# A change to a kernel

A Trainium2 kernel in raw Bass. Each change is traced through the code before it is run; then its result is given, and at the end why.

## The inputs

From the reference program:

~~~python
kernel_name = 'mk_adaln_ffn_d1_seqx_r4_1088e7'
~~~

The reference program's inputs, by name, type and shape:

~~~text
x: float32 [64, 64, 512]
itok_B_0_7: int32 [64]
L0_cond_weights: float32 [8, 64, 64]
L0_ffn_gate_w: float32 [8, 512]
L0_ffn_expert_fc1: float32 [8, 352, 512]
L0_ffn_expert_fc2: float32 [8, 352, 512]
L0_ffn_expert_proj: float32 [8, 512, 352]
L0_ffn_shared_fc1: float32 [1408, 512]
L0_ffn_shared_fc2: float32 [1408, 512]
L0_ffn_shared_proj: float32 [512, 1408]
L0_ffn_shared_gate_w: float32 [1, 512]
~~~

## The kernel

This version passes the check below. Parts that the changes do not touch are left out, as marked.

~~~python
from contextlib import ExitStack
import concourse.bass as bass
from concourse import mybir
ALU = mybir.AluOpType
ACT = mybir.ActivationFunctionType
AX_X = mybir.AxisListType.X
F32 = mybir.dt.float32
F32R = mybir.dt.float32r
BF16 = mybir.dt.bfloat16
I32 = mybir.dt.int32
U32 = mybir.dt.uint32
P = 128
BATCH, CIN, C = 64, 64, 512
DOUT = 64
# ... lines 15 to 23 stand in the diff
FCH = [(0, 128), (128, 128), (256, 96)]
FS = 1408
SCH = FS // P
PARTS = [list(range(0, 5)), list(range(5, 11))]
REGION = [[0, 1, 2, 3, 4], [3, 4, 5, 0, 1, 2]]
EARLY = [2, 3]
BT = 4
BLOCKS = TILES // BT
BN = BT * P
TS = 256
# ... lines 34 to 40 stand in the diff
_at = 0
for _name, _n in (("ident", P), ("before", P), ("rev", E * TILES), ("col", P), ("pidx", 1),
                  ("choice_tile", CHOICES), ("thr", THR), ("xtile", XT)):
    CONST[_name] = (_at, _n)
    _at += _n
NCONST = _at
def build_program(nc, x, subj, cond_w, gates, ew12, ewp, sw12, swp, consts, out):
    xf_dram = nc.dram_tensor("xf_rows", (TOKENS, C), F32, kind="Internal").ap()
    xt_dram = nc.dram_tensor("xf_transposed", (TILES, P, C), F32, kind="Internal").ap()
# ... lines 50 to 54 left out
    with ctx:
        def sb(name, shape, dt):
            return ctx.enter_context(nc.sbuf_tensor(name, shape, dt))
        def sem(name):
            return ctx.enter_context(nc.semaphore(name))
        cst = sb("cst", [P, NCONST], F32)
        gate_w = sb("gate_w", [P, KC, E + 1], F32)
        subj_sb = sb("subj_sb", [1, BATCH], I32)
        before_bf = sb("before_bf", [P, P], BF16)
        ones_bf = sb("ones_bf", [P, P], BF16)
        col_bf = sb("col_bf", [P, P], BF16)
        ctile_bf = sb("ctile_bf", [P, CHOICES], BF16)
# ... lines 67 to 77 left out
        x_hi = sb("x_hi", [P, KC, BN], F32R)
        x_lo = sb("x_lo", [P, KC, BN], F32R)
# ... lines 80 to 91 left out
        xt = sb("xt", [P, 2, KC, P], F32)
        xt_in = sb("xt_in", [P, BT, C], F32)
        free_at = [0]
        def temp(*shape, dt=F32, parts=P):
            n = 1
            for d in shape:
                n *= d
            words = n if dt != BF16 else n // 2
            a = raw12[0:parts, free_at[0]:free_at[0] + words]
            free_at[0] += words
            assert free_at[0] <= 5632
            a = a if dt == F32 else a.bitcast(dt)
            names = "abc"[:len(shape)]
            return a if len(shape) == 1 else a.rearrange(
                f"p ({' '.join(names)}) -> p {' '.join(names)}", **dict(zip(names, shape)))
        top1, top2, tmp, rest, total, scan = (temp(E, TILES) for _ in range(6))
        both_bf = temp(E, TILES, dt=BF16)
        small = temp(8, TILES)
        cmp_thr = temp(E, THR)
        percnt = temp(8, E)
        cmp_tile = temp(XT, E - 1, parts=1)
        te_f = temp(XT, parts=1)
        posf = temp(CHOICES)
        hi_i = temp(CHOICES, dt=I32)
# ... lines 116 to 126 stand in the diff
        ident = const("ident")
# ... lines 128 to 137 stand in the diff
        frow_stored = [sem(f"frow_stored{i}") for i in range(4)]
        ft_done = sem("ft_done")
        fxt_stored = [sem(f"fxt_stored{i}") for i in range(2)]
        fxt_ready = sem("fxt_ready")
        routed = sem("routed")
        logits_kept = sem("logits_kept")
# ... lines 144 to 148 left out
        ranks_done = sem("ranks_done")
        ranks_kept = sem("ranks_kept")
        ids_ready = sem("ids_ready")
        ids_used = sem("ids_used")
        routing_done = sem("routing_done")
        class Ffn:
            def __init__(self, n):
# ... lines 156 to 158 left out
                self.rows_loaded = [sem(f"{n}_rows{i}") for i in range(2)]
                self.t_done = sem(f"{n}_t_done")
                self.x_hi = sem(f"{n}_x_hi")
                self.x_lo = sem(f"{n}_x_lo")
# ... lines 163 to 168 left out
                self.o_kept = sem(f"{n}_o_kept")
        shared = [Ffn("s0"), Ffn("s1")]
# ... lines 171 to 178 left out
        def at_least(eng, s, value):
            if not isinstance(value, int) or value > 0:
                eng.wait_ge(s, value)
        def all_xf_stored(eng):
            for u in range(4):
                eng.wait_ge(frow_stored[u], 16 * (TILES // 4))
# ... lines 185 to 203 left out
        def _(sp):
            def front_load(t, u):
                sp.dma_start(x_tiles[:, u, :], x_rows[bass.ds(t * P, P), :]).then_inc(fx_loaded[u], 16)
            def front_store(t, u):
                sp.wait_ge(frow_ready, t + 1)
                sp.dma_start(xf_dram[bass.ds(t * P, P), :], rows[:, u, :]).then_inc(frow_stored[u], 16)
            def front_store_xt(t, u):
# ... lines 211 to 218 stand in the diff
                front_store(t, k % 4)
            sp.dma_start(subj_sb[:, :], subj).then_inc(maps_in, 16)
# ... lines 221 to 228 stand in the diff
                f, ch = shared[n], PARTS[n][q]
                sp.dma_start(raw12[:, (q % 5) * 1024:(q % 5 + 1) * 1024], sw12[ch]).then_inc(f.raw_loaded[q], 16)
                sp.dma_start(rawp[:, q * 512:(q + 1) * 512], swp[ch]).then_inc(f.raw_loaded[q], 16)
            def load_xt(n, b):
                sp.dma_start(xt_in[:, :, :], xt_dram[bass.ds(b * BT, BT), :, :].rearrange("r p n -> p r n")
                             ).then_inc(shared[n].rows_loaded[0], 16)
# ... lines 235 to 237 left out
            def store_res(n, b):
                sp.wait_ge(row_summed[n], BT * (b + 1))
                sp.dma_start((part_dram, out_rows)[n][bass.ds(b * BN, BN), :].rearrange("(r p) c -> p r c", p=P),
                             res[:, :, :]).then_inc(res_stored[n], 16)
            def shared_step(n, b):
                sp.wait_ge(shared[n].x_lo, b + 1)
                load_xt(n, b + 1)
# ... lines 245 to 255 stand in the diff
                store_res(0, b)
# ... lines 257 to 285 stand in the diff
                sp.dma_start(raw12[:, u * 2816:(u + 1) * 2816], ew12[bass.ds(e, 1), :, :].rearrange("e p n -> (e p) n")
                             ).then_inc(ex.raw_loaded[u], 16)
                w = ewp[bass.ds(e, 1), :, :].rearrange("e f c -> (e f) c")
                sp.dma_start(rawp[:, u * 1536:u * 1536 + 1024].rearrange("p (k c) -> p k c", k=2),
                             w[0:256, :].rearrange("(k p) c -> p k c", p=P)).then_inc(ex.raw_loaded[u], 16)
                sp.dma_start(rawp[0:96, u * 1536 + 1024:(u + 1) * 1536], w[256:F, :]).then_inc(ex.raw_loaded[u], 16)
            sp.wait_ge(routing_done, 1)
# ... lines 293 to 299 stand in the diff
                sp.dma_start(slot_dram[bass.ds(i * TS, TS), :].rearrange("(r p) c -> p r c", p=P),
                             res[:, 2 * u:2 * u + 2, :]).then_inc(y_stored[u], 16)
# ... lines 302 to 305 left out
            with sp.Fori(0, (XT - 3) // 2) as it:
# ... lines 307 to 314 left out
            sp.wait_ge(shared[1].w_lo, 1)
            load_raw(1, 5)
            store_y(XT - 1, 0)
            sp.wait_ge(res_stored[0], 16 * BLOCKS)
# ... lines 319 to 323 left out
            sp.wait_ge(res_stored[1], 16 * BLOCKS)
        @block.gpsimd
        def _(pool):
# ... lines 327 to 343 left out
            def gather_rows(i, u):
# ... lines 345 to 347 left out
                for r in range(2):
                    s = 2 * u + r
                    pool.indirect_dma_start(rows[:, s, :], None, xf_dram,
                                            bass.IndirectOffsetOnAxis(idx_stage[:, s:s + 1].bitcast(U32), 0),
                                            ).then_inc(ex.rows_loaded[u], 16)
# ... lines 353 to 367 left out
            pool.wait_ge(ex.rows_loaded[0], 32 * ((XT + 1) // 2))
# ... lines 369 to 374 left out
        def _(pe):
            def front_map(t, k, bank, loads):
                pe.wait_ge(fx_loaded[k % 4], 16 * loads)
                pe.wait_ge(map_ready, 2 * (t + 1))
                pe.matmul(bank[:, :], wblk[:, k % 4, :], x_tiles[:, k % 4, :], start=True, stop=True).then_inc(cond_done, 1)
# ... lines 380 to 421 stand in the diff
                for k in ks:
                    m = pe.transpose(bank_t[r % 2][:, k * P:(k + 1) * P], source[:, k * P:(k + 1) * P], ident)
                if KC - 1 in ks:
                    m.then_inc(f.t_done, 1)
            def product(dst, stat, moving, first, last, small=None):
                (sh, sl), (mh, ml) = stat, moving
                for i, (a, m) in enumerate(((sh, mh), (sh, ml), (sl, mh))):
                    mm = pe.matmul(dst, a, m, start=(first and i == 0), stop=(last and i == 2))
# ... lines 430 to 447 stand in the diff
                    for h in range(2):
                        for k in range(KC):
                            a = REGION[n][j] * 1024 + k * 256 + h * P
                            m = product(bank_h[2 * (j % 2) + h][:, :], (w12_hi[:, a:a + P], w12_lo[:, a:a + P]),
                                        (x_hi[:, k, :], x_lo[:, k, :]), k == 0, k == KC - 1)
# ... lines 453 to 466 stand in the diff
                    pe.wait_ge(logits_kept, LEAD + SLOTS * b + 3)
                for j in range(chunks):
                    if r == 0:
                        pe.wait_ge(f.h_lo, b * chunks + j + 1)
                        if isinstance(b, int) and b == 0:
                            pe.wait_ge(f.w_lo, 2 * j + 2)
                    c = slice(r * P, (r + 1) * P)
                    w = slice(REGION[n][j] * 512, (REGION[n][j] + 1) * 512)
                    m = product(bank_o[r % 2][:, :], (h_hi[:, j, c], h_lo[:, j, c]),
                                (wp_hi[:, w], wp_lo[:, w]), j == 0, j == chunks - 1)
                    if j == chunks - 1:
                        m.then_inc(f.o_full, 1)
# ... lines 479 to 525 stand in the diff
            for r in range(BT):
                shared_row(0, BLOCKS - 1, r)
            def expert_stage1(i, u):
                pe.wait_ge(ex.x_lo, 2 * (i + 1))
                pe.wait_ge(ex.w_lo, PIECES * i + KC)
                for j, (f0, fn) in enumerate(FCH):
                    at_least(pe, ex.h_mul, 3 * (i - 1) + j + 1)
# ... lines 533 to 538 left out
            def expert_stage2(i, u, following):
                pe.wait_ge(ex.w_lo, PIECES * (i + 1))
                if isinstance(i, int) and i == 0:
                    pe.wait_ge(shared[0].o_kept, TILES)
# ... lines 543 to 558 left out
            def expert_step(i, it, u):
                expert_stage1(i, u)
                pe.wait_ge(ex.rows_loaded[1 - u], 32 * (it + 1 + u))
# ... lines 562 to 569 left out
            pe.wait_ge(ex.o_kept, 2 * XT)
# ... lines 571 to 574 left out
            for r in range(BT):
                shared_row(1, BLOCKS - 1, r)
        @block.scalar
        def _(act):
            copy = lambda o, i: nc.scalar.activation(o, i, ACT.Copy)
            def front_rows(t, k, bank, stores):
                act.wait_ge(cond_done, t + 1)
                if not (isinstance(stores, int) and stores == 0):
# ... lines 583 to 595 stand in the diff
                act.wait_ge(f.t_done, n + r + 1)
                copy(x_hi[:, :, r * P:(r + 1) * P], bank_t[r % 2][:, :].rearrange("p (k t) -> p k t", k=KC)
                     ).then_inc(f.x_hi, 1)
            def split_shared(n, q):
# ... lines 600 to 606 stand in the diff
                        split_shared(n, j + ahead)
# ... lines 608 to 640 stand in the diff
            def split_w(i, u, part):
                pieces = list(expert_pieces(u))
                for k in part:
                    raw, hi, _ = pieces[k]
                    copy(hi, raw).then_inc(ex.w_hi, 1)
            def w_waits(i, u, loads):
                act.wait_ge(ex.raw_loaded[u], 48 * loads)
                at_least(act, ex.o_full, 2 * (i - 1))
            def keep_y(i, u, it):
                for r in range(2):
# ... lines 651 to 653 left out
                    copy(res[:, 2 * u + r, :], bank_o[r][:, :]).then_inc(ex.o_kept, 1)
            def expert_gate(i, j):
                fn = FCH[j][1]
                act.wait_ge(ex.h_full, 3 * i + j + 1)
                nc.scalar.activation(g_sb[0:fn, j * TS:(j + 1) * TS], bank_h[j][0:fn, 0:TS], ACT.Silu).then_inc(ex.g_ready, 1)
# ... lines 659 to 671 left out
            act.wait_ge(shared[0].o_full, TILES)
            split_w(0, 0, range(KC, PIECES))
            act.wait_ge(res_stored[0], 16 * BLOCKS)
# ... lines 675 to 686 left out
            with act.Fori(1, BLOCKS - 1) as b:
                shared_step(1, b)
            gates(1, BLOCKS - 1)
        @block.vector
        def _(dve):
            steps = [0]
            def link(ins):
# ... lines 694 to 704 stand in the diff
                if not (isinstance(stores, int) and stores == 0):
                    dve.wait_ge(fxt_stored[k % 2], 16 * stores)
                nc.vector.tensor_copy(xt[:, k % 2, :, :], bank[:, :].rearrange("p (k t) -> p k t", k=KC)
                                      ).then_inc(fxt_ready, 1)
            def front_logits(t, bank):
# ... lines 710 to 728 stand in the diff
            def over_e(a):
                return a.rearrange("p e t -> p t e")
            def spread(a):
                return a.unsqueeze(1).to_broadcast([P, E, TILES])
            def flat(a):
                return a.rearrange("p e t -> p (e t)")
# ... lines 735 to 740 left out
            def route_first():
# ... lines 742 to 744 left out
            def route_second():
# ... lines 746 to 748 left out
                nc.vector.tensor_tensor(tmp[:, :, :], lg, spread(small[:, 0, :]), ALU.subtract).then_inc(shifted, 1)
            def route_weights():
                dve.wait_ge(exps, 2)
                link(nc.vector.tensor_reduce(small[:, 3, :], over_e(tmp[:, :, :]), AX_X, ALU.add))
                link(nc.vector.reciprocal(p_top[:, 0, :], small[:, 3, :]))
                link(nc.vector.tensor_tensor(p_top[:, 1, :], p_top[:, 0, :], small[:, 2, :], ALU.mult))
                link(nc.vector.memset(tmp[:, :, :], 0.0))
# ... lines 756 to 763 stand in the diff
                ends = scan[:, :, TILES - 1:TILES].rearrange("p e t -> p (e t)")
                link(nc.vector.tensor_copy(prev[:, 1:E], ends[:, 0:E - 1]))
                link(nc.vector.tensor_tensor(cnt, ends, prev, ALU.subtract))
                link(nc.vector.tensor_tensor(cmp_thr[:, :, :], cnt.unsqueeze(2).to_broadcast([P, E, THR]),
                                             const("thr").unsqueeze(1).to_broadcast([P, E, THR]), ALU.is_gt))
                link(nc.vector.tensor_reduce(tiles, cmp_thr[:, :, :], AX_X, ALU.add))
            def tile_experts():
# ... lines 771 to 779 left out
            def choice_slots():
# ... lines 781 to 783 left out
                for k, mask in enumerate((top1, top2)):
                    link(nc.vector.tensor_tensor(tmp[:, :, :], mask[:, :, :], total[:, :, :], ALU.mult))
                    link(nc.vector.tensor_reduce(posf[:, k * TILES:(k + 1) * TILES], over_e(tmp[:, :, :]), AX_X, ALU.add))
            def slot_places():
                slots = slot_of[:, :, :].rearrange("p k t -> p (k t)")
                link(nc.vector.tensor_copy(slots, posf[:, :]))
                nc.vector.tensor_scalar(hi_i[:, :], slots, 7, None, ALU.logical_shift_right)
                link(nc.vector.tensor_scalar(lo_i[:, :], slots, P - 1, None, ALU.bitwise_and))
# ... lines 792 to 811 stand in the diff
                g = slice(tok * width, (tok + 1) * width)
                dve.wait_ge(f.g_ready, n + 1)
                nc.vector.tensor_tensor(h_sb[0:fn, g], bank2, g_sb[0:fn, g], ALU.mult).then_inc(f.h_mul, 1)
# ... lines 815 to 817 left out
                nc.vector.tensor_tensor(h_lo[0:fn, j, 0:width], h_sb[0:fn, g], h_hi[0:fn, j, 0:width], ALU.subtract
                                        ).then_inc(f.h_lo, 1)
            def rest_x(f, n, r):
                dve.wait_ge(f.x_hi, n + 1)
                c = slice(r * P, (r + 1) * P)
                nc.vector.tensor_tensor(x_lo[:, :, c], bank_t[r % 2][:, :].rearrange("p (k t) -> p k t", k=KC),
                                        x_hi[:, :, c], ALU.subtract).then_inc(f.x_lo, 1)
            def split_shared(n, q):
                for k, (raw, hi, lo) in enumerate(shared_pieces(n, q)):
                    dve.wait_ge(shared[n].w_hi, 2 * q + k + 1)
                    nc.vector.tensor_tensor(lo, raw, hi, ALU.subtract).then_inc(shared[n].w_lo, 1)
            def rest_xt(n, b):
                dve.wait_ge(shared[n].x_hi, b + 1)
                nc.vector.tensor_tensor(x_lo[:, :, :].rearrange("p k (r t) -> p r k t", r=BT),
# ... lines 832 to 846 stand in the diff
            def row_sum(n, b, r):
                f, t = shared[n], b * BT + r
                dve.wait_ge(f.o_full, t + 1)
                nc.vector.scalar_tensor_tensor(out=res[:, r, :], in0=bank_o[r % 2][:, :], scalar=s_gate[:, bass.ds(t, 1)],
                                               in1=res[:, r, :], op0=ALU.mult, op1=ALU.add).then_inc(f.o_kept, 1)
                if n == 0:
                    return
                dve.wait_ge(f.o_kept, t + 1)
                dve.wait_ge(picked_in[r % 2], 32 * (b * 2 + r // 2 + 1))
                for k in range(2):
                    last = nc.vector.scalar_tensor_tensor(out=res[:, r, :], in0=picked[:, r % 2, k, :],
                                                          scalar=p_top[:, k, bass.ds(t, 1)],
                                                          in1=res[:, r, :], op0=ALU.mult, op1=ALU.add)
                    if k == 0:
# ... lines 861 to 898 stand in the diff
                for k in part:
                    raw, hi, lo = pieces[k]
                    dve.wait_ge(ex.w_hi, PIECES * i + k + 1)
                    nc.vector.tensor_tensor(lo, raw, hi, ALU.subtract).then_inc(ex.w_lo, 1)
            def expert_hidden(i, j):
                fn = FCH[j][1]
                hidden(ex, 3 * i + j, j, fn, TS, bank_h[j][0:fn, TS:2 * TS], j)
# ... lines 906 to 914 left out
            dve.wait_ge(res_loaded[0], 16 * BLOCKS)
# ... lines 916 to 932 left out
            dve.wait_ge(res_loaded[1], 16 * BLOCKS)
            for r in range(BT):
                row_sum(1, BLOCKS - 1, r)
def constants():
    import numpy as np
    c = {
# ... lines 939 to 941 left out
        "col": np.tile(np.arange(P), (P, 1)),
        "pidx": np.arange(P)[:, None],
        "choice_tile": np.tile(np.arange(CHOICES) % TILES, (P, 1)),
# ... lines 945 to 948 left out
def kernel(x, itok_B_0_7, L0_cond_weights, L0_ffn_gate_w, L0_ffn_expert_fc1, L0_ffn_expert_fc2, L0_ffn_expert_proj,
# ... lines 950 to 954 left out
    gates = np.concatenate([np.asarray(L0_ffn_gate_w), np.asarray(L0_ffn_shared_gate_w)], axis=0)
# ... lines 956 to 978 left out
~~~

## The check

Each version is built for the chip and then run in the instruction-level simulator with its race detector on. The run must end, and the outputs must be finite and agree with the reference within bounds. A version can fail by a data race, a semaphore race, a deadlock, NaN or inf, wrong values, a read of memory that it has not written, or a refusal by the build. The simulator fills memory that was never written with NaN and refuses most reads of bytes that still belong to an earlier tile. The race detector takes semaphore waits and drains, with what follows from them, as order. Queue order serves between TensorE's matmuls and transposes, except in the row-tile case below; on another engine it does not order a compute instruction's write after an earlier compute instruction's read, whatever the distance. It also counts as data races, when nothing orders them, two engines on one PSUM bank and 32-partition quadrant, reads included; two matmuls from different row tiles of one tiling mode into one bank and quadrant; and two Pool instructions in which different Q7 cores both read or both write the same 16 partitions, the cores being counted from each operand's start partition. A wait on an engine's compute instruction covers its earlier compute instructions. Most reads of SBUF or PSUM bytes last written under another tensor's name are refused, padding included.

## Change 1, to the kernel above

~~~diff
--- before.py
+++ after.py
@@ -15,9 +15,10 @@
 NSUB = 8
 TOKENS = BATCH * DOUT
 TILES = TOKENS // P
-LEAD = 8
+LEAD = 4
 SLOTS = 8
-FRONT_BLOCKS = (TILES - LEAD) // SLOTS
+FULL = (TILES - LEAD) // SLOTS
+LAST = (TILES - LEAD) % SLOTS
 KC = C // P
 E = 8
 F = 352
@@ -34,7 +35,7 @@
 XT = 2 * TOKENS // TS + E - 1
 HALVES = 2 * XT
 CHOICES = 2 * TILES
-GRP = 16
+GRP = 8
 THR = TOKENS // TS
 BIG = -3.0e38
 CONST = {}
@@ -116,11 +117,11 @@
         lo_i = temp(CHOICES, dt=I32)
         half_bf = temp(CHOICES, dt=BF16)
         lane_bf = temp(CHOICES, dt=BF16)
-        ids_bf = temp(GRP, 2, HALVES, dt=BF16)
+        ids_bf = [temp(GRP, 2, HALVES, dt=BF16) for _ in range(2)]
         tok_f = temp(HALVES)
         pick_bf = picked[:, :, :, :].rearrange("p a b c -> p (a b c)").bitcast(BF16)
-        is_lane = pick_bf[:, 0:GRP * P].rearrange("p (g n) -> p g n", g=GRP)
-        is_half = pick_bf[:, GRP * P:GRP * (P + HALVES)].rearrange("p (g n) -> p g n", g=GRP)
+        is_lane = pick_bf[:, 0:2 * GRP * P].rearrange("p (u g n) -> p u g n", u=2, g=GRP)
+        is_half = pick_bf[:, 2 * GRP * P:GRP * (2 * P + HALVES)].rearrange("p (g n) -> p g n", g=GRP)
         def const(name, parts=P):
             a, n = CONST[name]
             return cst[0:parts, a:a + n]
@@ -128,10 +129,14 @@
         bank_t = [ctx.enter_context(nc.psum_tensor(f"bank_t{i}", [P, 512], F32)) for i in range(2)]
         bank_o = [ctx.enter_context(nc.psum_tensor(f"bank_o{i}", [P, 512], F32)) for i in range(2)]
         bank_h = [ctx.enter_context(nc.psum_tensor(f"bank_h{i}", [P, 512], F32)) for i in range(4)]
+        lead_bank = bank_t + bank_o
         consts_in = sem("consts_in")
+        ident_in = sem("ident_in")
+        gate_w_in = sem("gate_w_in")
         fx_loaded = [sem(f"fx_loaded{i}") for i in range(4)]
         maps_in = sem("maps_in")
         map_zeroed = sem("map_zeroed")
+        lead_hi = sem("lead_hi")
         map_ready = sem("map_ready")
         cond_done = sem("cond_done")
         frow_ready = sem("frow_ready")
@@ -211,8 +216,13 @@
                 sp.wait_ge(fxt_ready, t + 1)
                 sp.dma_start(xt_dram[bass.ds(t, 1), :, :].rearrange("t p n -> (t p) n"),
                              xt[:, u, :, :].rearrange("p k t -> p (k t)")).then_inc(fxt_stored[u], 16)
-            def front_slot(t, k, load):
-                front_store_xt(t - 1, (k - 1) % 2)
+            def lead_store(t):
+                front_store(t, t)
+                sp.wait_ge(fxt_ready, t + 1)
+                sp.dma_start(xt_dram[t], xt_in[:, t, :]).then_inc(fxt_stored[t % 2], 16)
+            def front_slot(t, k, load, follows=True):
+                if follows:
+                    front_store_xt(t - 1, (k - 1) % 2)
                 if load:
                     sp.wait_ge(cond_done, t + 1)
                     front_load(t + 4, k % 4)
@@ -221,8 +231,7 @@
             for k in range(2):
                 sp.dma_start(maps[64 * k:64 * k + 64, :, :], cond_w.rearrange("s c d -> c s d")).then_inc(maps_in, 16)
             front_load(0, 0)
-            sp.dma_start(cst[:, :], consts).then_inc(consts_in, 16)
-            sp.dma_start(gate_w[:, :, :], gates).then_inc(consts_in, 16)
+            sp.dma_start(cst[:, 0:P], consts[:, 0:P]).then_inc(ident_in, 16)
             for t in range(1, 4):
                 front_load(t, t)
             def load_raw(n, q):
@@ -245,11 +254,14 @@
                 store_res(n, b)
                 sp.wait_ge(res_stored[n], 16 * (b + 1))
                 load_res(n, b + 1)
-            def front_step(b, loads):
+            def front_step(b):
+                first = isinstance(b, int) and b == 0
                 for k in range(SLOTS):
-                    front_slot(LEAD + SLOTS * b + k, k, k < loads)
-                    if k == 1:
+                    front_slot(LEAD + SLOTS * b + k, k, True, not first or k > 0)
+                    if k == (4 if first else 1):
                         sp.wait_ge(shared[0].x_lo, b + 1)
+                        if first:
+                            sp.wait_ge(routed, LEAD)
                         for u in range(2):
                             sp.wait_ge(fxt_stored[u], 16 * (2 * b + 4))
                         load_xt(0, b + 1)
@@ -257,29 +269,28 @@
                 sp.wait_ge(res_stored[0], 16 * (b + 1))
                 load_res(0, b + 1)
             load_raw(0, 0)
+            sp.dma_start(gate_w[:, :, :], gates).then_inc(gate_w_in, 16)
             for t in range(4):
-                if t:
-                    front_store_xt(t - 1, (t - 1) % 2)
                 sp.wait_ge(cond_done, t + 1)
                 front_load(t + 4, t)
-                front_store(t, t)
+                if t == 0:
+                    load_raw(0, 1)
+            load_raw(0, 2)
+            for t in range(LEAD):
+                lead_store(t)
+            load_raw(0, 3)
+            load_raw(0, 4)
             load_res(0, 0)
-            for t in range(4, LEAD):
-                front_slot(t, t, True)
-                if t == 4:
-                    for u in range(2):
-                        sp.wait_ge(fxt_stored[u], 32)
-                    load_xt(0, 0)
-                    load_raw(0, 1)
-            for q in range(2, len(PARTS[0])):
-                load_raw(0, q)
-            with sp.Fori(0, FRONT_BLOCKS - 1) as b:
-                front_step(b, SLOTS)
-            front_step(FRONT_BLOCKS - 1, SLOTS - 4)
+            sp.dma_start(cst[:, P:NCONST], consts[:, P:NCONST]).then_inc(consts_in, 16)
+            front_step(0)
+            with sp.Fori(1, FULL) as b:
+                front_step(b)
+            for k in range(LAST):
+                front_slot(LEAD + SLOTS * FULL + k, k, False)
             front_store_xt(TILES - 1, 1)
             for u in range(2):
                 sp.wait_ge(fxt_stored[u], 16 * (TILES // 2))
-            with sp.Fori(FRONT_BLOCKS, FRONT_BLOCKS + 3) as b:
+            with sp.Fori(FULL, BLOCKS - 1) as b:
                 shared_step(0, b)
             def load_expert(i, u):
                 e = sp.value_load(tile_expert[0:1, bass.ds(i, 1)], min_val=0, max_val=E - 1)
@@ -293,7 +304,6 @@
             sp.wait_ge(shared[0].w_lo, 2 * len(PARTS[0]))
             load_expert(0, 0)
             load_expert(1, 1)
-            shared_step(0, BLOCKS - 2)
             store_res(0, BLOCKS - 1)
             def store_y(i, u):
                 sp.wait_ge(ex.o_kept, 2 * (i + 1))
@@ -380,42 +390,41 @@
             def front_transpose(t, k, c, bank):
                 if c == 0:
                     pe.wait_ge(frow_ready, t + 1)
-                    at_least(pe, fxt_ready, t)
+                    if not (isinstance(t, int) and t < LEAD):
+                        pe.wait_ge(fxt_ready, t)
                 m = pe.transpose(bank[:, c * P:(c + 1) * P], rows[:, k % 4, c * P:(c + 1) * P], ident)
                 if c == KC - 1:
                     m.then_inc(ft_done, 1)
-            def front_route(t, k, c, bank):
+            def front_route(t, k, c, bank, source=None):
                 if c == 0:
                     pe.wait_ge(fxt_ready, t + 1)
-                    at_least(pe, logits_kept, t)
-                m = pe.matmul(bank[:, 0:E + 1], xt[:, k % 2, c, :], gate_w[:, c, :], start=(c == 0), stop=(c == KC - 1))
+                    if not (isinstance(t, int) and t < 2):
+                        pe.wait_ge(logits_kept, t)
+                m = pe.matmul(bank[:, 0:E + 1], xt[:, k % 2, c, :] if source is None else source, gate_w[:, c, :], start=(c == 0), stop=(c == KC - 1))
                 if c == KC - 1:
                     m.then_inc(routed, 1)
             for t in range(LEAD):
-                at_least(pe, frow_ready, t - 1)
-                front_map(t, t, bank_h[t % 2], t // 4 + 1)
-                if t == 1:
-                    pe.wait_ge(consts_in, 32)
+                front_map(t, t, bank_h[t], 1)
+            pe.wait_ge(ident_in, 16)
+            for t in range(LEAD):
                 for c in range(KC):
-                    if t >= 1:
-                        front_transpose(t - 1, t - 1, c, bank_t[(t - 1) % 2])
+                    front_transpose(t, t, c, lead_bank[t])
+            pe.wait_ge(gate_w_in, 16)
+            pe.wait_ge(frow_ready, LEAD)
+            for t in range(2):
                 for c in range(KC):
-                    if t >= 2:
-                        front_route(t - 2, t - 2, c, bank_o[t % 2])
-            def front_piece(b, k, c, bank):
+                    front_route(t, t, c, bank_h[2 + t], xt_in[:, t, c * P:(c + 1) * P])
+            def front_piece(b, k, c, bank, slots):
                 t = LEAD + SLOTS * b + k
-                front_transpose(t - 1, k - 1, c, bank_t[1])
-                front_route(t - 2, k - 2, c, bank)
+                lead = isinstance(b, int) and b == 0
+                if k <= slots and not (lead and k == 0):
+                    front_transpose(t - 1, k - 1, c, bank_t[1])
+                if k <= slots + 1:
+                    front_route(t - 2, k - 2, c, bank, xt_in[:, t - 2, c * P:(c + 1) * P] if lead and k < 2 else None)
             def front_slot_map(b, k):
                 t = LEAD + SLOTS * b + k
                 pe.wait_ge(frow_ready, t)
                 front_map(t, k, bank_t[0], 2 * b + (LEAD + k) // 4 + 1)
-            def last_piece(k, c):
-                if k == 0:
-                    front_transpose(TILES - 1, 3, c, bank_t[1])
-                    front_route(TILES - 2, 0, c, bank_o[1])
-                else:
-                    front_route(TILES - 1, 1, c, bank_o[1])
             def transpose_rows(f, n, r, source, ks=range(KC)):
                 if 0 in ks:
                     at_least(pe, f.x_lo, n + r - 1)
@@ -430,18 +439,16 @@
                     if small:
                         small(i)
                 return mm
-            def shared_stage1(n, b, between=None, front=False, last_front=False):
+            def shared_stage1(n, b, between=None, front=0):
                 f, chunks = shared[n], len(PARTS[n])
                 pe.wait_ge(f.x_lo, b + 1)
                 for j in range(chunks):
                     if isinstance(b, int) and b == 0:
                         pe.wait_ge(f.w_lo, 2 * j + 1)
-                    if front or last_front:
+                    if front:
                         if j == 0:
                             at_least(pe, f.o_kept, BT * b)
-                            if isinstance(b, int) and b == 0:
-                                pe.wait_ge(frow_ready, LEAD)
-                        if j == 1 and not (isinstance(b, int) and b == 0):
+                        if j == 1:
                             pe.wait_ge(logits_kept, LEAD + SLOTS * b - 2)
                     last = max(q for q in range(-2, j) if q % chunks % 2 == j % 2)
                     at_least(pe, f.h_mul, b * chunks + last + 1)
@@ -453,14 +460,12 @@
                             if h == 1 and k == KC - 1:
                                 m.then_inc(f.h_full, 1)
                             if h == 1 and front:
-                                front_piece(b, j, k, bank_o[1])
-                            if h == 1 and last_front and j < 2:
-                                last_piece(j, k)
-                    if front:
+                                front_piece(b, j, k, bank_o[1], front)
+                    if j < front:
                         front_slot_map(b, j)
                     if between:
                         between(j)
-            def shared_row(n, b, r, front=False):
+            def shared_row(n, b, r, front=0):
                 f, chunks = shared[n], len(PARTS[n])
                 at_least(pe, f.o_kept, b * BT + r - 1)
                 if front and r == 1:
@@ -479,47 +484,42 @@
                     if front and r < 3 and j >= 1:
                         if r == 0 and j == 1:
                             pe.wait_ge(f.h_mul, b * chunks + chunks - 1)
-                        front_piece(b, chunks + r, j - 1, bank_h[3])
-                if front and r < 3:
+                        front_piece(b, chunks + r, j - 1, bank_h[3], front)
+                if r < 3 and chunks + r < front:
                     front_slot_map(b, chunks + r)
-            def shared_step(n, b, between=None, front=False, last_front=False):
-                shared_stage1(n, b, between, front, last_front)
+            def shared_step(n, b, between=None, after_row=None, front=0):
+                shared_stage1(n, b, between, front)
                 for r in range(BT):
                     shared_row(n, b, r, front)
-            def rank_products(j):
-                if j != 0:
-                    return
+                    if after_row:
+                        after_row(r)
+            def rank_products():
                 both = both_bf[:, :, :].rearrange("p e t -> p (e t)")
                 pe.wait_ge(both_ready, 1)
-                pe.wait_ge(shared[0].o_kept, (FRONT_BLOCKS + 1) * BT)
-                pe.matmul(bank_o[0][:, 0:E * TILES], before_bf[:, :], both, start=True, stop=True)
-                pe.matmul(bank_o[1][:, 0:E * TILES], ones_bf[:, :], both, start=True, stop=True).then_inc(ranks_done, 1)
+                pe.matmul(bank_t[0][:, 0:E * TILES], before_bf[:, :], both, start=True, stop=True)
+                pe.matmul(bank_t[1][:, 0:E * TILES], ones_bf[:, :], both, start=True, stop=True).then_inc(ranks_done, 1)
             def slot_table(g):
-                if g >= CHOICES // GRP:
-                    return
+                pe.wait_ge(ids_ready, g + 1)
                 if g == 0:
-                    pe.wait_ge(shared[0].o_kept, (FRONT_BLOCKS + 2) * BT)
-                pe.wait_ge(ids_ready, g + 1)
+                    pe.wait_ge(ranks_kept, 1)
                 for j in range(GRP):
-                    m = pe.matmul(bank_o[0][:, 0:2 * HALVES], is_lane[:, j, :],
-                                  ids_bf[:, j, :, :].rearrange("p a b -> p (a b)"),
+                    m = pe.matmul(bank_t[0][:, 0:2 * HALVES], is_lane[:, g % 2, j, :],
+                                  ids_bf[g % 2][:, j, :, :].rearrange("p a b -> p (a b)"),
                                   start=(g == 0 and j == 0), stop=(g == CHOICES // GRP - 1 and j == GRP - 1))
                 m.then_inc(ids_used, 1)
-            shared_step(0, 0, front=True)
-            with pe.Fori(1, FRONT_BLOCKS) as b:
-                shared_step(0, b, front=True)
-            shared_step(0, FRONT_BLOCKS, last_front=True)
-            shared_stage1(0, FRONT_BLOCKS + 1, rank_products)
-            pe.wait_ge(ranks_kept, 1)
-            for r in range(BT):
-                shared_row(0, FRONT_BLOCKS + 1, r)
-            shared_stage1(0, FRONT_BLOCKS + 2, slot_table)
+            def at(steps):
+                return lambda j: [step() for step in steps.get(j, [])]
+            def table(g):
+                return [lambda: slot_table(g)]
+            shared_step(0, 0, front=SLOTS)
+            with pe.Fori(1, FULL) as b:
+                shared_step(0, b, front=SLOTS)
+            shared_step(0, FULL, front=LAST)
+            shared_step(0, FULL + 1, at({3: [rank_products]}))
+            shared_step(0, FULL + 2, None, at({0: table(0)}))
+            shared_step(0, FULL + 3, at({0: table(1), 2: table(2), 3: table(3), 4: table(4)}), at({0: table(5)}))
+            shared_stage1(0, BLOCKS - 1, at({1: table(6), 2: table(7)}))
             pe.wait_ge(routing_done, 1)
-            for r in range(BT):
-                shared_row(0, FRONT_BLOCKS + 2, r)
-            for b in range(FRONT_BLOCKS + 3, BLOCKS - 1):
-                shared_step(0, b)
-            shared_stage1(0, BLOCKS - 1)
             pe.wait_ge(ex.rows_loaded[0], 32)
             for r in range(2):
                 transpose_rows(ex, 0, r, rows[:, r, :])
@@ -583,13 +583,11 @@
                     act.wait_ge(frow_stored[k % 4], 16 * stores)
                     act.wait_ge(ft_done, t - 3)
                 copy(rows[:, k % 4, :], bank[:, :]).then_inc(frow_ready, 1)
-            for t in range(LEAD):
-                front_rows(t, t, bank_h[t % 2], t // 4)
             def front_slot(b, k):
                 front_rows(LEAD + SLOTS * b + k, k, bank_t[0], 2 * b + (LEAD + k) // 4)
             def split_xt(n, b):
                 f = shared[n]
-                act.wait_ge(f.rows_loaded[0], 16 * (b + 1))
+                act.wait_ge(f.rows_loaded[0], 16 * (b + n))
                 copy(x_hi[:, :, :].rearrange("p k (r t) -> p r k t", r=BT),
                      xt_in[:, :, :].rearrange("p r (k t) -> p r k t", k=KC)).then_inc(f.x_hi, 1)
             def split_x(f, n, r):
@@ -600,7 +598,7 @@
                 act.wait_ge(shared[n].raw_loaded[q], 32)
                 for raw, hi, _ in shared_pieces(n, q):
                     copy(hi, raw).then_inc(shared[n].w_hi, 1)
-            def gates(n, b, ahead=0, front=False):
+            def gates(n, b, ahead=0, front=0):
                 f, chunks = shared[n], len(PARTS[n])
                 for j in range(chunks):
                     if ahead and j + ahead < chunks:
@@ -608,33 +606,41 @@
                     act.wait_ge(f.h_full, b * chunks + j + 1)
                     nc.scalar.activation(g_sb[:, (j % 2) * BN:(j % 2 + 1) * BN], bank_h[2 * (j % 2)][:, :], ACT.Silu
                                          ).then_inc(f.g_ready, 1)
-                    if front:
+                    if j < front:
                         front_slot(b, j)
             def block_gate(b):
                 act.wait_ge(logits_kept, BT * (b + 1))
                 nc.scalar.activation(s_gate[:, bass.ds(b * BT, BT)],
                                      logits[:, E, bass.ds(b * BT, BT)], ACT.Sigmoid).then_inc(gate_ready, 1)
-            def shared_step(n, b, ahead=0, front=False):
+            def shared_step(n, b, ahead=0, front=0):
                 gates(n, b, ahead, front)
                 if n == 0:
                     block_gate(b)
+                late = SLOTS - 1 if front == SLOTS else len(PARTS[0])
+                for k in range(len(PARTS[0]), late):
+                    front_slot(b, k)
                 split_xt(n, b + 1)
-                if front:
-                    for k in range(len(PARTS[0]), SLOTS):
-                        front_slot(b, k)
+                for k in range(late, front):
+                    front_slot(b, k)
             def routing_exps():
                 act.wait_ge(shifted, 1)
                 nc.scalar.activation(tmp[:, :, :], tmp[:, :, :], ACT.Exp).then_inc(exps, 1)
                 nc.scalar.activation(small[:, 2, :], small[:, 2, :], ACT.Exp).then_inc(exps, 1)
+            for t in range(LEAD):
+                front_rows(t, t, bank_h[t], 0)
             split_shared(0, 0)
-            split_xt(0, 0)
+            for t in range(LEAD):
+                act.wait_ge(fxt_ready, t + 1)
+                copy(x_hi[:, :, t * P:(t + 1) * P], xt_in[:, t, :].rearrange("p (k t) -> p k t", k=KC)
+                     ).then_inc(lead_hi, 1)
             split_shared(0, 1)
-            shared_step(0, 0, EARLY[0], True)
-            with act.Fori(1, FRONT_BLOCKS) as b:
-                shared_step(0, b, front=True)
-            shared_step(0, FRONT_BLOCKS)
+            shared_step(0, 0, EARLY[0], SLOTS)
+            with act.Fori(1, FULL) as b:
+                shared_step(0, b, front=SLOTS)
+            shared_step(0, FULL, front=LAST)
+            shared_step(0, FULL + 1)
             routing_exps()
-            with act.Fori(FRONT_BLOCKS + 1, BLOCKS - 1) as b:
+            with act.Fori(FULL + 2, BLOCKS - 1) as b:
                 shared_step(0, b)
             gates(0, BLOCKS - 1)
             block_gate(BLOCKS - 1)
@@ -694,11 +700,6 @@
                 steps[0] += 1
                 ins.then_inc(dve_step, 1)
                 dve.wait_ge(dve_step, steps[0])
-            dve.wait_ge(consts_in, 32)
-            nc.vector.memset(ones_bf[:, :], 1.0)
-            nc.vector.tensor_copy(before_bf[:, :], const("before"))
-            nc.vector.tensor_copy(col_bf[:, :], const("col"))
-            link(nc.vector.tensor_copy(ctile_bf[:, :], const("choice_tile")))
             def front_xt(t, k, bank, stores):
                 dve.wait_ge(ft_done, t + 1)
                 at_least(dve, routed, t - 1)
@@ -710,19 +711,12 @@
                 dve.wait_ge(routed, t + 1)
                 nc.vector.tensor_copy(logits[:, :, bass.ds(t, 1)].rearrange("p e t -> p (e t)"), bank[:, 0:E + 1]
                                       ).then_inc(logits_kept, 1)
-            for t in range(1, LEAD):
-                front_xt(t - 1, t - 1, bank_t[(t - 1) % 2], (t - 1) // 2)
-                if t >= 2:
-                    front_logits(t - 2, bank_o[t % 2])
-            def front_slot(b, k):
+            def front_slot(b, k, slots):
                 t = LEAD + SLOTS * b + k
-                front_xt(t - 1, k - 1, bank_t[1], 4 * b + (LEAD + k - 1) // 2)
-                front_logits(t - 2, bank_o[1] if k < len(PARTS[0]) else bank_h[3])
-            def front_last(j):
-                if j == 0:
-                    front_xt(TILES - 1, 3, bank_t[1], (TILES - 1) // 2)
-                if j < 2:
-                    front_logits(TILES - 2 + j, bank_o[1])
+                if k <= slots and not (isinstance(b, int) and b == 0 and k == 0):
+                    front_xt(t - 1, k - 1, bank_t[1], 4 * b + (LEAD + k - 1) // 2)
+                if k <= slots + 1:
+                    front_logits(t - 2, bank_o[1] if k < len(PARTS[0]) else bank_h[3])
             lg = logits[:, 0:E, :]
             rev = const("rev").rearrange("p (e t) -> p e t", e=E)
             prev, cnt, tiles, upto, first, off, zero = (percnt[:, k, :] for k in range(7))
@@ -756,8 +750,8 @@
                 link(nc.vector.memset(percnt[:, :, :], 0.0))
             def expert_starts():
                 dve.wait_ge(ranks_done, 1)
-                nc.vector.tensor_copy(flat(rest), bank_o[0][:, 0:E * TILES])
-                nc.vector.tensor_copy(flat(total), bank_o[1][:, 0:E * TILES]).then_inc(ranks_kept, 1)
+                nc.vector.tensor_copy(flat(rest), bank_t[0][:, 0:E * TILES])
+                nc.vector.tensor_copy(flat(total), bank_t[1][:, 0:E * TILES]).then_inc(ranks_kept, 1)
                 dve.wait_ge(ranks_kept, 1)
                 link(nc.vector.tensor_tensor_scan(out=flat(scan), data0=flat(total), data1=flat(tmp), initial=0.0,
                                                   op0=ALU.add, op1=ALU.add))
@@ -792,20 +786,20 @@
                 nc.vector.tensor_copy(half_bf[:, :], hi_i[:, :])
                 link(nc.vector.tensor_copy(lane_bf[:, :], lo_i[:, :]))
             def choice_ids(g):
-                at_least(dve, ids_used, g)
+                at_least(dve, ids_used, g - 1)
                 c = slice(g * GRP, (g + 1) * GRP)
-                nc.vector.tensor_tensor(is_lane, col_bf[:, :].unsqueeze(1).to_broadcast([P, GRP, P]),
+                nc.vector.tensor_tensor(is_lane[:, g % 2, :, :], col_bf[:, :].unsqueeze(1).to_broadcast([P, GRP, P]),
                                         lane_bf[:, c].unsqueeze(2).to_broadcast([P, GRP, P]), ALU.is_equal)
                 link(nc.vector.tensor_tensor(is_half, col_bf[:, 0:HALVES].unsqueeze(1).to_broadcast([P, GRP, HALVES]),
                                              half_bf[:, c].unsqueeze(2).to_broadcast([P, GRP, HALVES]), ALU.is_equal))
-                nc.vector.tensor_scalar(ids_bf[:, :, 0, :], is_half, const("pidx"), None, ALU.mult)
-                nc.vector.tensor_tensor(ids_bf[:, :, 1, :], is_half,
+                nc.vector.tensor_scalar(ids_bf[g % 2][:, :, 0, :], is_half, const("pidx"), None, ALU.mult)
+                nc.vector.tensor_tensor(ids_bf[g % 2][:, :, 1, :], is_half,
                                         ctile_bf[:, c].unsqueeze(2).to_broadcast([P, GRP, HALVES]), ALU.mult
                                         ).then_inc(ids_ready, 1)
             def slot_tokens():
                 dve.wait_ge(ids_used, CHOICES // GRP)
-                link(nc.vector.tensor_copy(tok_f[:, :], bank_o[0][:, 0:HALVES]))
-                link(nc.vector.scalar_tensor_tensor(out=tok_f[:, :], in0=bank_o[0][:, HALVES:2 * HALVES], scalar=float(P),
+                link(nc.vector.tensor_copy(tok_f[:, :], bank_t[0][:, 0:HALVES]))
+                link(nc.vector.scalar_tensor_tensor(out=tok_f[:, :], in0=bank_t[0][:, HALVES:2 * HALVES], scalar=float(P),
                                                     in1=tok_f[:, :], op0=ALU.mult, op1=ALU.add))
                 nc.vector.tensor_copy(token_of[:, :], tok_f[:, :]).then_inc(routing_done, 1)
             def hidden(f, n, j, fn, width, bank2, tok):
@@ -832,15 +826,13 @@
                                         xt_in[:, :, :].rearrange("p r (k t) -> p r k t", k=KC),
                                         x_hi[:, :, :].rearrange("p k (r t) -> p r k t", r=BT), ALU.subtract
                                         ).then_inc(shared[n].x_lo, 1)
-            def hiddens(n, b, ahead=0, between=None, front=False, last_front=False):
+            def hiddens(n, b, ahead=0, between=None, front=0):
                 f, chunks = shared[n], len(PARTS[n])
                 for j in range(chunks):
                     if ahead and j + ahead < chunks:
                         split_shared(n, j + ahead)
                     if front:
-                        front_slot(b, j)
-                    if last_front:
-                        front_last(j)
+                        front_slot(b, j, front)
                     hidden(f, b * chunks + j, j, P, BN, bank_h[2 * (j % 2) + 1][:, :], j % 2)
                     if between:
                         between(j)
@@ -861,38 +853,54 @@
                         last.then_inc(pick_half, 1)
                         dve.wait_ge(pick_half, t + 1)
                 last.then_inc(picked_used, 1)
-            def shared_tail(n, b, front=False):
+            def shared_tail(n, b, front=0):
                 if n == 0:
                     dve.wait_ge(gate_ready, b + 1)
                 dve.wait_ge(res_loaded[n], 16 * (b + 1))
                 for r in range(BT):
                     if front and r < 3:
-                        front_slot(b, len(PARTS[0]) + r)
+                        front_slot(b, len(PARTS[0]) + r, front)
                     row_sum(n, b, r)
-                    if r == 0:
+                    if r == (2 if front == SLOTS else 0):
                         rest_xt(n, b + 1)
             def steps_of(at):
                 return lambda j: at[j]() if j in at else None
+            for t in range(LEAD):
+                dve.wait_ge(ft_done, t + 1)
+                nc.vector.tensor_copy(xt_in[:, t, :], lead_bank[t][:, :]).then_inc(fxt_ready, 1)
             split_shared(0, 0)
-            rest_xt(0, 0)
+            for t in range(LEAD):
+                dve.wait_ge(lead_hi, t + 1)
+                c = slice(t * P, (t + 1) * P)
+                lo = nc.vector.tensor_tensor(x_lo[:, :, c], xt_in[:, t, :].rearrange("p (k t) -> p k t", k=KC),
+                                             x_hi[:, :, c], ALU.subtract)
+            lo.then_inc(shared[0].x_lo, 1)
+            for t in range(2):
+                front_logits(t, bank_h[2 + t])
             split_shared(0, 1)
-            hiddens(0, 0, EARLY[0], front=True)
-            shared_tail(0, 0, front=True)
-            with dve.Fori(1, FRONT_BLOCKS) as b:
-                hiddens(0, b, front=True)
-                shared_tail(0, b, front=True)
-            hiddens(0, FRONT_BLOCKS, between=steps_of({2: route_first, 3: route_second}), last_front=True)
-            shared_tail(0, FRONT_BLOCKS)
+            hiddens(0, 0, EARLY[0], front=SLOTS)
+            shared_tail(0, 0, front=SLOTS)
+            with dve.Fori(1, FULL) as b:
+                hiddens(0, b, front=SLOTS)
+                shared_tail(0, b, front=SLOTS)
+            hiddens(0, FULL, front=LAST)
+            shared_tail(0, FULL, front=LAST)
+            dve.wait_ge(consts_in, 16)
+            nc.vector.memset(ones_bf[:, :], 1.0)
+            nc.vector.tensor_copy(before_bf[:, :], const("before"))
+            nc.vector.tensor_copy(col_bf[:, :], const("col"))
+            link(nc.vector.tensor_copy(ctile_bf[:, :], const("choice_tile")))
+            hiddens(0, FULL + 1, between=steps_of({0: route_first, 1: route_second}))
+            shared_tail(0, FULL + 1)
             route_weights()
-            hiddens(0, FRONT_BLOCKS + 1, between=steps_of({1: expert_starts, 2: tile_experts, 3: choice_slots, 4: slot_places}))
-            shared_tail(0, FRONT_BLOCKS + 1)
-            choice_ids(0)
-            hiddens(0, FRONT_BLOCKS + 2, between=lambda j: choice_ids(j + 1) if j + 1 < CHOICES // GRP else slot_tokens() if j == 4 else None)
-            shared_tail(0, FRONT_BLOCKS + 2)
-            for b in range(FRONT_BLOCKS + 3, BLOCKS - 1):
-                hiddens(0, b)
-                shared_tail(0, b)
-            hiddens(0, BLOCKS - 1)
+            expert_starts()
+            hiddens(0, FULL + 2, between=steps_of({0: tile_experts, 1: choice_slots, 2: slot_places, 3: lambda: choice_ids(0)}))
+            shared_tail(0, FULL + 2)
+            choice_ids(1)
+            hiddens(0, FULL + 3, between=lambda j: choice_ids(j + 2) if j < 4 else None)
+            shared_tail(0, FULL + 3)
+            choice_ids(6)
+            hiddens(0, BLOCKS - 1, between=steps_of({0: lambda: choice_ids(7), 2: slot_tokens}))
             dve.wait_ge(gate_ready, BLOCKS)
             def split_w(i, u, part):
                 pieces = list(expert_pieces(u))
~~~

### Trace

1. The hunks in order.
- Constants: `LEAD` 8→4, `FULL=3`, `LAST=4`, `GRP` 16→8.
- Scratch: `ids_bf` becomes two halves. `is_lane` gets a `u` dimension, and `is_half` is cut to 8 groups.
- Names: `lead_bank`, `ident_in`, `gate_w_in`, `lead_hi`.
- SP: `lead_store`; const load split in two; load order; `front_step(b)`; `load_xt(0, 0)` gone.
- PE: lead maps into `bank_h[0..3]`, lead transposes into `lead_bank`. First routes go to `bank_h[2..3]` from `xt_in`. Front slots are parameterised by `front`; ranks and table move to `bank_t`.
- ACT: lead rows; `x_hi` filled per tile with `lead_hi`; `split_xt(0, 0)` gone; `split_xt` waits `16 * (b + n)`.
- DVE: lead copies into `xt_in`, per-tile `x_lo`; `rest_xt(0, 0)` gone; `rest_xt` call at r=2; routing steps moved.

2. Scratch space. Before, `ids_bf` was 16·2·78 = 2496 bf16, 1248 words. Now it is 2·624 = 1248 words, so `free_at` does not move. `is_lane` still ends at 2·8·128 = 2048, and `is_half` ends at 8·(256+78) = 2672, below the old 16·206 = 3296.

3. Are the lead banks ordered? PE writes `bank_h[t]` and increments `cond_done`. ACT waits `cond_done, t + 1`, copies to `rows[:, t]`, and increments `frow_ready`. PE transposes after `ident_in` 16 and `frow_ready, t + 1` into bank_t0, t1, o0, o1. DVE waits `ft_done, t + 1`, copies to `xt_in[:, t, :]`, and increments `fxt_ready`. Routes 0 and 1 overwrite `bank_h[2]` and `bank_h[3]` after `frow_ready, LEAD`, that is after all four ACT reads. Ordered.

4. Does block 0 overwrite a bank still being read? `shared_stage1` waits `shared[0].x_lo, 1`. That increment sits on the last DVE subtract, and a wait on an engine's compute instruction covers its earlier compute instructions, so the four lead copies are done. Hence bank_t0 (slot map 0) and bank_o1 (route of tile 2) are free. Chunk 1 writes `bank_h[2]` after `logits_kept, LEAD + SLOTS * b - 2` = 2, after both early logits reads. Closed there.

5. Slot loads: tiles 4..7 are loaded in the lead. In `front_slot(..., k, True, not first or k > 0)` the third argument is `load` and the fourth `follows`, so k=0 of block 0 still loads tile 8 and skips only the store of tile 3, which `lead_store(3)` made. The last full block, b=2, k=7, loads tile 31. PE's `fx_loaded` count at b=0, k=0 is 0+1+1 = 2, which matches the second load of slot 0.

6. `xt_in` reuse by `load_xt(0, 1)`: SP at k=4 waits x_lo 1, routed 4 and `fxt_stored[u]` 64. Stores by then are tiles 0..7, four on each semaphore, so 64 is reachable. Routes 2 and 3 read `xt_in` in block 0's chunks 0 and 1, and `routed` 4, which SP awaits, is route 3's increment. ACT readers are covered through `lead_hi`, then x_lo. No race, no stall.

7. Counts of `rows_loaded` and `x_hi`, since the first load and split are gone. For n=0 the first `load_xt` is b=1, so `rows_loaded[0]` holds 16·b, and `act.wait_ge(f.rows_loaded[0], 16 * (b + n))` matches: 16 for b=1. What about `x_hi`? Lead copies say `.then_inc(lead_hi, 1)`, not `x_hi`. The only `shared[0].x_hi` increment made on ACT up to block 0 is `split_xt`'s `.then_inc(f.x_hi, 1)`, and the ACT code from the lead through block 0 stands entirely in the diff. So after `split_xt(0, 1)`, `shared[0].x_hi` is 1.

8. The reader is `rest_xt`: `dve.wait_ge(shared[n].x_hi, b + 1)`. This line lies between hunks and is unchanged; the adjoining hunk begins two lines lower. In block 0, `shared_tail(0, 0, front=SLOTS)` at r=2 calls `rest_xt(0, 1)`, which waits x_hi ≥ 2. The value is 1.

9. Can a second increment come? It would be `split_xt(0, 2)` in ACT's `shared_step(0, 1)`, reached after `gates(0, 1)`. That waits `f.h_full, 6`. PE gives h_full 6 only in block 1's `shared_stage1`, which begins `pe.wait_ge(f.x_lo, 2)`. `x_lo` is 1 from the lead, and its second increment is the tensor_tensor in `rest_xt(0, 1)`, behind the very wait in question. The cycle is DVE → ACT → PE → DVE, with nothing outside it. `split_x` also increments `f.x_hi`, but ACT calls no `split_x` in the printed code before block 1.

10. Does DVE reach that wait? Chunks 0..4 use slots 0..4. ACT's `late` is 7, so slots 5 and 6 come before `split_xt(0, 1)` and slot 7 after. DVE at r=2 handles slot 7, which needs the transpose of tile 10 (ACT slot 6) and the route of tile 9. Both are available. `gate_ready` 1 needs `logits_kept` 4, met early in block 0. So DVE arrives at x_hi ≥ 2 on every schedule.

11. Remaining places, briefly. `ids_bf` and `is_lane` double buffering waits `ids_used, g - 1`, which frees the half used by g−2. `is_half` is read only by DVE. Rank products in `bank_t` follow the front slots. All of these run after block 0. Left out are the pool's map code and any other `consts_in` waiters, so nothing is taken from them.

12. Weighing: the lead, its banks and the first slots are ordered on the printed lines. The stale count in `rest_xt` is certain: a removed `x_hi` increment with an unchanged `b + 1`. Forecast: the three engines stop in block 0/1 with DVE waiting on `s0_x_hi` ≥ 2, a deadlock, before any output is complete.

Verdict before the run: it deadlocks (chance of passing: 3 in 100).

### Result

The version deadlocked.

~~~text
DeadlockException: Deadlock detected!
simulate(): machine quiescent with 8 timeline(s) still parked — deadlock:
  Core 0: PE waits for DVE, DVE waits for ACT, ACT waits for PE.
  The program has branches, so an instruction said to be still to come may never run.
  Core 0: PE is stuck at I-1532 (RegisterAlu, just before kernel.py:438): s0_x_lo (Sem145) is 1 and must be >= 2. DVE I-5117 (TensorTensor, kernel.py:825) would add 1, but DVE is stuck at it; 5 more instructions would add to it.
  Core 0: DVE is stuck at I-5117 (TensorTensor, kernel.py:825): s0_x_hi (Sem144) is 1 and must be >= 2. ACT I-4609 (Activation, kernel.py:579) would add 1, but comes 40 instructions after I-4509, where ACT is stuck; 3 more instructions would add to it.
  Core 0: ACT is stuck at I-4509 (Activation, kernel.py:607): s0_h_full (Sem146) is 5 and must be >= 6. PE I-1578 (Matmult, kernel.py:438) would add 1, but comes 34 instructions after I-1532, where PE is stuck; 29 more instructions would add to it.
  Core 0: PL is stuck at I-6301 (FusedRegOps, just before kernel.py:343): cond_done (Sem111) is 12 and must be >= 13. PE I-1594 (Matmult, kernel.py:389) would add 1, but comes 39 instructions after I-1532, where PE is stuck; 11 more instructions would add to it.
  Core 0: SP is stuck at I-149 (DMACopy, kernel.py:249): s0_o_kept (Sem152) is 3 and must be >= 4. DVE I-5119 (TensorScalarPtr, kernel.py:842) would add 1, but comes 1 instruction after I-5117, where DVE is stuck; 24 mo
~~~

## Trying a fix

Step 8 already found the fault, and step 9 its cycle: DVE stands at `s0_x_hi` 1, must be >= 2; PE at `s0_x_lo` 1, must be >= 2; ACT at `s0_h_full` 5, must be >= 6. `rest_xt` needs `b + n`, the count `split_xt` already uses.

~~~diff
--- before.py
+++ after.py
@@ -822,5 +822,5 @@
                     nc.vector.tensor_tensor(lo, raw, hi, ALU.subtract).then_inc(shared[n].w_lo, 1)
             def rest_xt(n, b):
-                dve.wait_ge(shared[n].x_hi, b + 1)
+                dve.wait_ge(shared[n].x_hi, b + n)
                 nc.vector.tensor_tensor(x_lo[:, :, :].rearrange("p k (r t) -> p r k t", r=BT),
                                         xt_in[:, :, :].rearrange("p r (k t) -> p r k t", k=KC),
~~~

`rest_xt(0, 1)` now waits for 1, exactly the increment of `split_xt(0, 1)`; for n=1 the count stays `b + 1`. `x_lo` still reaches `b + 1`, since the lead gives its first. The risk is the moved routing, which this deadlock hid: reuse of the single `is_half` likely rests on left-out waits in `hidden`. Counts of `ids_ready` and `ids_used` in blocks 5 to 7 close on paper, so a pass is likelier than not. Chance of passing: 80 in 100.

The patched version passed the check.

The run confirms that `b + n` cures the fault: `rest_xt` again waits for exactly the split that it reads. It adds no further order, and gives up no overlap and no part of the change. The forecast's remark on `is_half` guessed at left-out lines of `hidden`; the pass does not show which wait orders that reuse. The patched version was not run on a chip.

## Why change 1 failed

A wait whose only remaining increments lie behind itself never ends; the code and the message's ring of waits show that here. Before the change, `split_xt(0, 0)` gave `shared[0].x_hi` its first increment, so `b + 1` was the exact count for both values of `n`. The page "Debugging Trainium Hangs" of the Trainium skill lists unsatisfiable semaphore waits as a cause of hangs, so a chip would hang as well (not run).

The trace in hindsight. The forecast before the first run was right. Steps 7 to 9 decided it, and step 10, that DVE reaches the wait, is confirmed by DVE standing at it. The pass of the patched version agrees, in the simulator, with the lead banks, `xt_in` reuse and double buffering of steps 3 to 6 and 11. Step 11 notes that `is_half` is read only by DVE, but that alone does not order its next write after those reads: `ids_used, g - 1` speaks for the group before the last. Step 11 also set aside the pool's map code and other `consts_in` waiters as left out.

To carry over. When a change removes an increment of a semaphore or moves it to another one, recount every wait on the old semaphore on all engines, including wait lines that the diff does not touch.
